# A change to a kernel

A Trainium2 kernel in raw Bass. Each change is traced through the code before it is run; then its result is given, and at the end why.

## The kernel

This version passes the check below. Parts that the changes do not touch are left out, as marked.

~~~python
from contextlib import ExitStack
import concourse.bass as bass
from concourse import mybir
from concourse.alu_op_type import AluOpType as ALU
ACT = mybir.ActivationFunctionType
AX = mybir.AxisListType
F32 = mybir.dt.float32
BF16 = mybir.dt.bfloat16
I32 = mybir.dt.int32
U16 = mybir.dt.uint16
P = 128
U = 16
BIG = float(1 << 20)
EPS = 1e-5
class Phase(ExitStack):
# ... lines 16 to 20 left out
    def zero(self):
        self.nc.clear_and_free_semaphores(self.sems)
        self.nc.all_engine_barrier()
    def sem(self, name):
        self.sems.append(self.nc.alloc_semaphore(f"{name}_{self.number}"))
        return self.sems[-1]
# ... lines 27 to 42 left out
def tick(eng, ticks):
    eng.sem_inc(ticks, 1)
class Shapes:
    def __init__(s, n, d, edges, experts, hid0, gin_hid, hid1):
        s.N, s.D, s.E, s.X = n, d, edges, experts
        s.H0, s.HG, s.H1 = hid0, gin_hid, hid1
        s.NB = -(-n // P)
# ... lines 50 to 52 left out
        bound = (edges + s.NB * (P - 1)) // P
# ... lines 54 to 60 stand in the diff
    c.part = sb("part", [P, 1], F32)
    c.ident = sb("ident", [P, P], F32)
    c.identb = sb("identb", [P, P], BF16)
    c.ones = sb("ones", [P, P], F32)
# ... lines 65 to 71 stand in the diff
        parti = x.enter_context(nc.sbuf_tensor("parti", [P, 1], I32))
# ... lines 73 to 93 left out
def edges(nc, sh, c, dram, src, dst, weight, x):
    NB, EP, NT, D = sh.NB, sh.EP, sh.NT, sh.D
    with Phase(nc) as cx:
        sb = lambda n, s, t: cx.enter_context(nc.sbuf_tensor(n, s, t))
        ps = lambda n, s, t: cx.enter_context(nc.psum_tensor(n, s, t))
        sem = lambda n: cx.sem(n)
# ... lines 100 to 106 left out
        hot = sb("hot", [P, NB, EP], U16)
        scan = sb("scan", [P, 2, EP], F32)
        place = sb("place", [P, EP], F32)
# ... lines 110 to 125 left out
        base0 = sb("before", [P, NB], F32)
# ... lines 127 to 129 left out
        mv = sb("mv", [P, NB, 2], F32)
        sd = sb("sd", [P, NB], F32)
        rs = sb("rs", [P, NB], F32)
        shift = sb("e_shift", [P, NB], F32)
        rest = sb("rest", [P, 2, D], F32)
        psT = ps("psTot", [P, 2, 512], F32)[:, :, 0:NB]
# ... lines 136 to 146 left out
        counted = sem("counted")
# ... lines 148 to 155 left out
        stored = sem("stored")
# ... lines 157 to 159 left out
        scanned, placed = sem("scanned"), sem("e_placed")
# ... lines 161 to 165 left out
        ticks = cx.sem("ticks")
        block = cx.enter_context(nc.Block())
        @block.sync
        def _(s):
# ... lines 170 to 178 left out
            s.dma_start(c.x[0:sh.LAST, NB - 1, :], x[(NB - 1) * P:sh.N, :]).then_inc(xloaded, 16)
            s.dma_start(wt[0:P - 1, :], weight[0:(P - 1) * EP].rearrange("(p t) -> p t", t=EP)).then_inc(wloaded, 16)
            s.dma_start(wt[P - 1:P, 0:sh.ELAST],
# ... lines 182 to 193 stand in the diff
            def low(b):
# ... lines 195 to 207 left out
            def after(ins):
                ins.then_inc(step, 1)
                v.wait_ge(step, n.next())
# ... lines 211 to 315 left out
        def _(a):
# ... lines 317 to 319 left out
            for b in range(NB + 2):
                if b < NB:
                    a.activation(c.xn[:, b, :], c.x[:, b, :], ACT.Identity, bias=shift[:, b:b + 1],
                                 scale=rs[:, b:b + 1]).then_inc(norm_done, 1)
# ... lines 324 to 329 left out
def order_records(nc, sh, c, dram):
    NB, EP = sh.NB, sh.EP
    with Phase(nc) as cx:
        sb = lambda n, s, t: cx.enter_context(nc.sbuf_tensor(f"or_{n}", s, t))
        block_of = sb("block", [P, EP], I32)
        hot = sb("hot", [P, EP], U16)
        one = sb("one", [P, EP], BF16)
        scan = sb("scan", [P, EP], F32)
        place = sb("place", [P, EP], F32)
        placei = sb("placei", [P, EP], I32)
        at = sb("at", [P, 1], I32)
        row = sb("row", [P, 4], F32)
        step, placed, taken, sent, ticks = (cx.sem(n) for n in ("or_step", "or_placed", "or_taken", "or_sent", "or_ticks"))
# ... lines 343 to 348 left out
            def after(ins):
                ins.then_inc(step, 1)
                v.wait_ge(step, n.next())
# ... lines 352 to 382 left out
def spread_rows(nc, sh, c, dram):
    D, NT, ROW = sh.D, sh.NT, sh.ROW
    turns = NT // U
    with Phase(nc) as cx:
        sb = lambda n, s, t: cx.enter_context(nc.sbuf_tensor(n, s, t))
        ps = lambda n, s, t: cx.enter_context(nc.psum_tensor(n, s, t))
        sem = lambda n: cx.sem(n)
        hot = sb("hot1", [P, U, P], BF16)
        hotT = sb("hotT", [P, U, P], BF16)
        pay = sb("pay", [P, U, ROW], F32)
        place = sb("placei", [P, U], I32)
# ... lines 394 to 396 left out
        sent = [sem(f"sent{j}") for j in range(U)]
# ... lines 398 to 403 left out
        ticks = cx.sem("ticks")
# ... lines 405 to 408 left out
            def turn(i, first):
                at = windows_of(nc, s, regs, c.start[0], i, sh.E)
                for j in range(U):
                    if not first:
                        s.wait_ge(key_done, U * i + j - U + 1)
                    s.dma_start(c.rec[:, bass.ds(U * i + j, 1), :],
                                dram.rec[bass.ds(at[j], P), :].rearrange("(p o) f -> p o f", o=1)).then_inc(rec_in[j], 16)
# ... lines 416 to 418 left out
            def turn(i, first):
                for j in range(U):
                    t = U * i + j
                    v.wait_ge(rec_in[j], 16 * i + 16)
                    if not first:
                        v.wait_ge(sent[j], 16 * i)
                    w = bass.ds(t, 1)
                    v.tensor_scalar(hot[:, j, :], c.row[:, :], c.base[0][:, w], c.rec[:, w, 1],
                                    ALU.add, ALU.is_equal).then_inc(hot_done, 1)
                    v.tensor_copy(pay[:, j, D:D + 1], c.rec[:, w, 0])
                    v.tensor_tensor(place[:, j:j + 1], c.rec[:, w, 3], c.skip[:, w], ALU.add).then_inc(key_done, 1)
# ... lines 430 to 449 left out
            def turn(i, first):
                for h in range(0, U, 2):
                    turn_pair(i, first, h)
                    if h:
                        spread_pair(i, first, h - 2)
                    else:
                        if not first:
                            spread_pair(i - 1, False, U - 2)
                        t.load(regs, c.blkno[0][0:1, bass.ds(i * U, U)])
# ... lines 459 to 474 left out
            def turn(i, first):
                for h in range(0, U, 2):
                    copy_pair(i, first, h)
                    if h:
                        scale_pair(i, h - 2)
                    elif not first:
                        scale_pair(i - 1, U - 2)
# ... lines 482 to 485 left out
            def turn(i, first):
                for j in range(U):
                    g.wait_ge(pay_done, U * i + j + 1)
                    tick(g, ticks)
                    g.indirect_dma_start(dram.spread, bass.IndirectOffsetOnAxis(ap=place[:, j:j + 1], axis=0),
                                         pay[:, j, :], None, bounds_check=sh.E - 1, oob_is_err=False).then_inc(sent[j], 16)
# ... lines 492 to 494 left out
def reduce_loop(v, c, blkno, sh, regs, mark, parts, F, psA, summed, added):
    NT, B, LAG = sh.NT, 8, 7
# ... lines 497 to 503 left out
    def turn(i, first):
        for j in range(U):
            mark(i, j)
            if j >= LAG:
                add(j - LAG, U * i + j - LAG)
            elif not first:
                add(U - LAG + j, U * i + j - LAG)
            if j == LAG - 1:
                v.load(regs, blkno[0:1, bass.ds(i * U, U)])
# ... lines 513 to 518 left out
def reduce_rows(nc, sh, c, dram):
    D, NT, ROW = sh.D, sh.NT, sh.ROW
    turns = NT // U
    B = 8
    with Phase(nc) as cx:
        sb = lambda n, s, t: cx.enter_context(nc.sbuf_tensor(n, s, t))
        sem = lambda n: cx.sem(n)
        rows = sb("rows", [P, U, ROW], F32)
        hot = sb("hot2", [P, U, P], F32)
        psA = cx.enter_context(nc.psum_tensor("psA", [P, B, 512], F32))
        row_in = [sem(f"row_in{j}") for j in range(U)]
# ... lines 530 to 533 left out
        ticks = cx.sem("ticks")
# ... lines 535 to 537 left out
            def turn(i, first):
                at = windows_of(nc, eng, regs, c.start[1], i, sh.E)
                for j in range(half, U, 2):
                    if not first:
                        eng.wait_ge(summed, U * i + j - U + 1)
                    eng.dma_start(rows[:, j, :], dram.spread[bass.ds(at[j], P), :]).then_inc(row_in[j], 16)
# ... lines 544 to 562 left out
            def turn(i, first):
                for j in range(U):
                    t.wait_ge(hot_done, U * i + j + 1)
                    if not first or j >= B:
                        t.wait_ge(added, U * i + j - B + 1)
                    t.matmul(psA[:, j % B, 0:D], hot[:, j, :], rows[:, j, 0:D], start=True, stop=True).then_inc(summed, 1)
# ... lines 569 to 573 left out
        r.c, r.sh = c, sh
# ... lines 575 to 587 left out
    D, NB = sh.D, sh.NB
    KC = D // P
    with Phase(nc) as cx:
        sb = lambda n, s, t: cx.enter_context(nc.sbuf_tensor(n, s, t))
        ps = lambda n, s, t: cx.enter_context(nc.psum_tensor(n, s, t))
        sem = lambda n: cx.sem(n)
        wt = sb("w0", [P, 2 * KC, D], F32)
        bias = sb("b0", [P, D], F32)
        xin = sb("l_in", [P, 2, 2 * D], F32)
        xT = sb("l_inT", [P, 2, 2 * D], F32)
        psT = ps("l_psT", [P, 2, 512], F32)
        psO = ps("l_psO", [P, 2, 512], F32)
        w_in = sem("w_in")
        copied = sem("copied")
        turned = sem("turned")
        xT_done = sem("xT_done")
        out_done = sem("out_done")
        step = sem("l_step")
        ticks = cx.sem("ticks")
# ... lines 607 to 669 left out
def flat(ap):
    return ap.rearrange("p o d -> p (o d)")
class Mlp:
    def __init__(m, nc, cx, c, name, kc, hc, o, func):
        sb = lambda n, s, t: cx.enter_context(nc.sbuf_tensor(f"{name}_{n}", s, t))
        ps = lambda n, s, t: cx.enter_context(nc.psum_tensor(f"{name}_{n}", s, t))
        sem = lambda n: cx.sem(f"{name}_{n}")
# ... lines 677 to 681 left out
        m.xin = sb("xin", [P, 2, kc * P], F32)
        m.xT = sb("xT", [P, 2, kc * P], F32)
        m.hT = sb("hT", [P, 2, hc * P], F32)
        m.psT = ps("psT", [P, 2, 512], F32)
        m.psH = ps("psH", [P, 2, m.banks * 512], F32)
        m.psO = ps("psO", [P, 2, 512], F32)
        m.w_in = sem("w_in")
        m.ready = sem("ready")
        m.turned = sem("turned")
        m.xT_done = sem("xT_done")
# ... lines 692 to 695 left out
    def tensor(m, t, nb, w_wait, per_ready=1):
# ... lines 697 to 700 left out
        def turn(b, j):
            t.wait_ge(m.ready, b + 1)
            t.wait_ge(m.xT_done, b + 1)
            for k in range(m.kc):
                ins = t.transpose(m.psT[:, j, k * P:(k + 1) * P], m.xin[:, j, k * P:(k + 1) * P], m.ident[:, :])
            ins.then_inc(m.turned, 1)
# ... lines 707 to 729 left out
    def scalar(m, a, nb, after=None):
# ... lines 731 to 754 left out
    NB, D = sh.NB, sh.D
    with Phase(nc) as cx:
        norm, added = cx.sem("ns_norm"), cx.sem("ns_added")
# ... lines 758 to 778 left out
    X = val.shape[-1]
# ... lines 780 to 790 left out
    D, X = sh.D, sh.X
    KC = D // P
    cap = float(-(-sh.N * 5 // (4 * X)))
    with Phase(nc) as cx:
        sb = lambda n, s, t: cx.enter_context(nc.sbuf_tensor(n, s, t))
        ps = lambda n, s, t: cx.enter_context(nc.psum_tensor(n, s, t))
        sem = lambda n: cx.sem(n)
# ... lines 798 to 803 left out
        down = sb("down", [P, 1, X], F32)
        hot = [sb(f"r_hot{q}", [P, 1, X], F32) for q in range(2)]
        key = sb("r_key", [P, 1, X], F32)
        cop = sb("r_cop", [P, 1, X], F32)
        tmp = sb("r_tmp", [P, 1, 1], F32)
        best = sb("r_best", [P, 1, 2], F32)
        num = sb("r_num", [P, 2], F32)
        psM = ps("psM", [P, KC, P], F32)
        psR = ps("psR", [P, 512], F32)
        w_in, summed, mean_done, logits, step, to_exp, exp_done = (
            sem(n) for n in ("rw_in", "r_summed", "r_mean", "r_logits", "r_step", "r_to_exp", "r_exp"))
        ticks = cx.sem("ticks")
# ... lines 816 to 841 left out
            def after(ins):
                ins.then_inc(step, 1)
                v.wait_ge(step, n.next())
# ... lines 845 to 875 left out
def ffn0(nc, sh, c, w1, b1, w2, b2):
    D, NB, X, H = sh.D, sh.NB, sh.X, sh.H0
    KC, HC = D // P, H // P
    with Phase(nc) as cx:
        sb = lambda n, s, t: cx.enter_context(nc.sbuf_tensor(n, s, t))
        sem = lambda n: cx.sem(n)
# ... lines 882 to 885 left out
        ticks = cx.sem("ticks")
# ... lines 887 to 939 left out
def residual0(nc, sh, c, gamma, beta):
    D, NB = sh.D, sh.NB
    G = 5
    groups = [(a, min(a + G, NB)) for a in range(0, NB, G)]
    with Phase(nc) as cx:
        sb = lambda n, s, t: cx.enter_context(nc.sbuf_tensor(n, s, t))
        sem = lambda n: cx.sem(n)
# ... lines 947 to 949 left out
        w_in, shifted, norm, scaled, moved, new = (sem(n) for n in ("g_in", "shifted", "normed", "scaled", "moved", "new"))
# ... lines 951 to 957 left out
        def _(a):
            a.wait_ge(shifted, 2)
            for z, (lo, hi) in enumerate(groups):
                for b in range(lo, hi):
                    a.activation(c.xn[:, b, :], c.xn[:, b, :], ACT.Identity, bias=shift[:, b:b + 1],
                                 scale=c.rs[:, b:b + 1]).then_inc(norm, 1)
# ... lines 964 to 972 left out
        def _(v):
# ... lines 974 to 977 left out
            def scale(z):
# ... lines 979 to 999 left out
def table1(nc, sh, c, table, eps1):
    D, NB, NT = sh.D, sh.NB, sh.NT
    G = 5
    with Phase(nc) as cx:
        scale = cx.enter_context(nc.sbuf_tensor("t_scale", [P, 2], F32))
        rs1 = cx.enter_context(nc.sbuf_tensor("t_rs", [P, NB], F32))
        shift = cx.enter_context(nc.sbuf_tensor("t_shift", [P, NB], F32))
        norm, stored, eps_in, scaled = (cx.sem(n) for n in ("t_norm", "t_stored", "t_eps_in", "t_scaled"))
# ... lines 1008 to 1034 left out
class Gather:
    def __init__(m, nc, cx, c, sh, name, table, F, sums):
        sb = lambda n, s, t: cx.enter_context(nc.sbuf_tensor(f"{name}_{n}", s, t))
        sem = lambda n: cx.sem(f"{name}_{n}")
        m.c, m.sh, m.table, m.F, m.sums = c, sh, table, F, sums
        m.H, m.B = U // 2, 4
        m.turns = sh.NT // U
# ... lines 1042 to 1052 stand in the diff
    def issue(m, g):
        def turn(i, first):
            for j in range(U):
                if not first:
                    g.wait_ge(m.summed, U * i + j - U + 1)
                if j % m.H == 0:
                    g.wait_ge(m.ready, 2 * i + j // m.H + 1)
                tick(g, m.ticks)
                g.indirect_dma_start(m.rows[:, j, :], None, m.table,
                                     bass.IndirectOffsetOnAxis(ap=m.idx[:, j:j + 1], axis=0)).then_inc(m.row_in[j], 16)
        loop(g, m.turns, turn)
    def window(m, t, i, j):
# ... lines 1065 to 1069 left out
        t.matmul(m.psA[:, j % m.B, 0:m.F], m.hot[:, j, :], m.rows[:, j, :], start=True, stop=True).then_inc(m.summed, 1)
    def prepare(m, v, i, h):
        H, c = m.H, m.c
        w = bass.ds(U * i + H * h, H)
        if not (isinstance(i, int) and i == 0):
# ... lines 1075 to 1081 stand in the diff
        v.wait_ge(m.summed, U * i + j + 1)
        if not (isinstance(i, int) and i == 0 and j == 0):
            v.wait_ge(m.added, U * i + j)
        a = flat(m.sums[:, bass.ds(blk, 1), :])
        v.tensor_tensor(a, m.psA[:, j % m.B, 0:m.F], a, ALU.add).then_inc(m.added, 1)
# ... lines 1087 to 1093 stand in the diff
    KC, HC = D // P, H // P
    with Phase(nc) as cx:
        sb = lambda n, s, t: cx.enter_context(nc.sbuf_tensor(f"g1_{n}", s, t))
        ps = lambda n, s: cx.enter_context(nc.psum_tensor(f"g1_{n}", s, F32))
        sem = lambda n: cx.sem(f"g1_{n}")
        m = Gather(nc, cx, c, sh, "g1", table, D, c.xn)
        wa, wb, wc = sb("wa", [P, KC, H], F32), sb("wb", [P, HC, H], F32), sb("wc", [P, HC, H], F32)
        ba, bb = sb("ba", [P, HC], F32), sb("bb", [P, HC], F32)
        scale = sb("scale", [P, 2], F32)
# ... lines 1103 to 1109 stand in the diff
        block = cx.enter_context(nc.Block())
        @block.sync
        def _(s):
            reg = s.alloc_register("sp_g1")
            with nc.allow_non_contiguous_dma(reason="a few hundred biases"):
                s.dma_start(wa[:, :, :], w1a.rearrange("(k p) n -> p k n", p=P)).then_inc(w_in, 16)
# ... lines 1116 to 1120 left out
            def store(i):
# ... lines 1122 to 1124 left out
                s.dma_start(table2[bass.ds(blk * P, P), :], out[:, :]).then_inc(stored, 16)
            with s.Fori(2, NB + 2) as i:
                store(i)
            s.wait_ge(stored, 16 * NB)
        @block.gpsimd
        def _(g):
# ... lines 1131 to 1138 stand in the diff
                    ins = t.transpose(psT[:, k * P:(k + 1) * P], xin[:, k * P:(k + 1) * P], c.ident[:, :])
                ins.then_inc(turned, 1)
            def first(i, z):
                if z == 0:
                    t.wait_ge(xT_done, i)
# ... lines 1144 to 1174 left out
            def turn(i):
                for j in range(U):
                    m.window(t, i, j)
                    if not (isinstance(i, int) and i < 2):
                        network(i, j)
# ... lines 1180 to 1185 left out
        def _(a):
            reg = a.alloc_register("ac_g1")
            a.wait_ge(w_in, 80)
            a.wait_ge(scaled, 1)
            def network(i):
# ... lines 1191 to 1205 left out
                if not (isinstance(i, int) and i == 2):
                    a.wait_ge(stored, 16 * i - 32)
                a.copy(out[:, :], psO[:, :]).then_inc(out_done, 1)
                a.activation(flat(c.agg[:, bass.ds(blk, 1), :]), psO[:, :], ACT.Copy, scale=scale[:, 1:2]).then_inc(kept, 1)
            network(2)
            with a.Fori(3, NB + 2) as i:
                network(i)
# ... lines 1213 to 1222 stand in the diff
            for j in range(m.H, U):
                m.add(v, regs, i - 1, j)
        v.load(regs, m.c.blkno[0][0:1, bass.ds(i * U, U)])
        if after and not (isinstance(i, int) and i < 3):
            after(i - 1)
# ... lines 1228 to 1235 stand in the diff
    for j in range(m.H, U):
        m.add(v, regs, m.turns - 1, j)
    if after:
        after(m.turns - 1)
        after(m.turns)
def gather_gin2(nc, sh, c, table, b2a, w2b, b2b):
    D, NB, H = sh.D, sh.NB, sh.HG
    HC = H // P
    with Phase(nc) as cx:
        sb = lambda n, s, t: cx.enter_context(nc.sbuf_tensor(f"g2_{n}", s, t))
        ps = lambda n, s: cx.enter_context(nc.psum_tensor(f"g2_{n}", s, F32))
        sem = lambda n: cx.sem(f"g2_{n}")
# ... lines 1248 to 1250 left out
        psT, psO = ps("psT", [P, 512]), ps("psO", [P, 512])
        names = ("w_in", "picked", "turned", "act", "down", "taken", "step")
        w_in, picked, turned, act, down, taken, step = (sem(n) for n in names)
# ... lines 1254 to 1256 left out
        def _(s):
            with nc.allow_non_contiguous_dma(reason="a few hundred biases"):
                s.dma_start(w[:, :, :], w2b.rearrange("(k p) n -> p k n", p=P)).then_inc(w_in, 16)
                s.dma_start(bh[:, :], b2a.rearrange("(h p) -> p h", p=P)).then_inc(w_in, 16)
                s.dma_start(bo[:, :], b2b.partition_broadcast(P)).then_inc(w_in, 16)
        @block.gpsimd
        def _(g):
# ... lines 1264 to 1273 stand in the diff
                    ins = t.transpose(psT[:, k * P:(k + 1) * P], hin[:, k * P:(k + 1) * P], c.ident[:, :])
# ... lines 1275 to 1288 left out
            def turn(i):
                for j in range(U):
                    m.window(t, i, j)
                    if not (isinstance(i, int) and i < 2):
                        network(i, j)
# ... lines 1294 to 1297 left out
        def _(a):
            reg = a.alloc_register("ac_g2")
# ... lines 1300 to 1315 left out
        @block.vector
# ... lines 1317 to 1323 stand in the diff
                x = flat(c.x[:, bass.ds(blk, 1), :])
                v.wait_ge(down, i - 1)
                v.tensor_tensor(x, psO[:, 0:D], x, ALU.add).then_inc(taken, 1)
                v.wait_ge(taken, i + 1)
                v.tensor_tensor(x, x, bo[:, :], ALU.add).then_inc(step, 1)
# ... lines 1329 to 1344 stand in the diff
        xT = sb("x_inT", [P, 2, D], F32)
        S = [P, NB, X]
        lg, cop, key = sb("x_lg", S, F32), sb("x_cop", S, F32), sb("x_key", S, F32)
        hot = [sb(f"x_hot{q}", S, F32) for q in range(2)]
        down = sb("x_down", S, F32)
        best = sb("x_best", [P, NB, 2], F32)
        tmp = sb("x_tmp", [P, NB, 1], F32)
        wts = sb("x_wts", [P, NB, 2], F32)
        first = sb("x_first", S, F32)
        valid = sb("x_valid", [P, NB], F32)
        ends, nt = sb("x_ends", [P, X], F32), sb("x_nt", [P, X], F32)
# ... lines 1356 to 1361 stand in the diff
        eno = sb("x_eno", [P, MT], F32)
        bpart = sb("x_bpart", [sh.X, 3, D], BF16)
        brest = sb("x_brest", [sh.X, 2, D], F32)
        psT = ps("x_psT", [P, 2, 512], F32)
# ... lines 1366 to 1377 stand in the diff
            s.dma_start(wgt[:, :, :], wg.rearrange("(k p) n -> p k n", p=P)).then_inc(w_in, 16)
            s.dma_start(bgt[:, :], bg.partition_broadcast(P)).then_inc(w_in, 16)
# ... lines 1380 to 1385 stand in the diff
            s.dma_start(dram.bias.rearrange("q e n -> e q n"), bpart[:, :, :]).then_inc(bout, 16)
            s.wait_ge(bout, 16)
# ... lines 1388 to 1394 stand in the diff
            s.wait_ge(e_in, 32 * X)
        @block.gpsimd
        def _(g):
            g.iota(numi[:, :], [[P, NB]], base=1, channel_multiplier=1).then_inc(iota_done, 1)
            g.iota(tni[:, :], [[1, MT]], base=0, channel_multiplier=0).then_inc(iota_done, 1)
# ... lines 1400 to 1413 stand in the diff
            t.sem_inc(lg_done, 2)
            t.wait_ge(w_in, 32)
            def turn(b, j):
                t.wait_ge(copied, b + 1)
                t.wait_ge(xT_done, b + 1)
                for k in range(KC):
                    ins = t.transpose(psT[:, j, k * P:(k + 1) * P], xin[:, j, k * P:(k + 1) * P], c.ident[:, :])
                ins.then_inc(turned, 1)
# ... lines 1422 to 1435 left out
            t.wait_ge(marked, 1)
# ... lines 1437 to 1442 stand in the diff
            a.wait_ge(b_in, 16)
# ... lines 1444 to 1454 left out
        def _(v):
            n = Count()
            def after(ins):
                ins.then_inc(step, 1)
                v.wait_ge(step, n.next())
# ... lines 1460 to 1463 left out
            v.tensor_tensor(bpart[:, 2, :], brest[:, 1, :], bpart[:, 1, :], ALU.subtract).then_inc(bsplit, 2)
# ... lines 1465 to 1478 stand in the diff
                v.wait_ge(lg_done, b + 3)
                v.tensor_tensor(flat(lg[:, bass.ds(b, 1), :]), psG[:, j, 0:X], bgt[:, :], ALU.add).then_inc(added, 1)
# ... lines 1481 to 1485 left out
            v.nop().then_inc(to_exp, 1)
            vb = valid[:, :].rearrange("p (b o) -> p b o", o=1).to_broadcast(S)
            after(v.tensor_tensor(key[:, :, :], hot[0][:, :, :], hot[1][:, :, :], ALU.add))
            v.tensor_tensor(key[:, :, :], key[:, :, :], vb, ALU.mult).then_inc(marked, 1)
            v.wait_ge(exp_done, 1)
# ... lines 1491 to 1501 stand in the diff
            after(v.memset(first[:, 0, :], 0.0))
# ... lines 1503 to 1511 left out
            ntb = nt[:, :].rearrange("p (o e) -> p o e", o=1).to_broadcast(S)
            after(v.scalar_tensor_tensor(first[:, :, :], ntb, 128.0, first[:, :, :], ALU.mult, ALU.add))
            after(v.tensor_scalar(valid[:, :], valid[:, :], -BIG, BIG, ALU.mult, ALU.add))
# ... lines 1515 to 1551 stand in the diff
            for j in range(R):
                body(j, j, j == 0)
            with eng.Fori(1, MT // R - 1) as i:
                for j in range(R):
                    body(R * i + j, j, False)
            for j in range(R):
                body(MT - R + j, j, False)
        def pairs_before(n, j):
            return 16 * (n // 2) if isinstance(n, int) else 8 * (n - j) + 16 * (j // 2)
        @block.sync
# ... lines 1562 to 1574 stand in the diff
            regs = [t.alloc_register(f"pe_e{k}") for k in range(R + 1)]
            expert = lambda k: t.snap(regs[k], min_val=0, max_val=X - 1)
            def turn(n, j):
                t.wait_ge(row_in[j], 16 * (n // R) + 16 if isinstance(n, int) else 4 * (n - j) + 16)
                if not (isinstance(n, int) and n == 0):
                    t.wait_ge(xT_done, n)
                for k in range(KC):
                    ins = t.transpose(psX[:, k * P:(k + 1) * P], rows[:, j, k * P:(k + 1) * P], c.ident[:, :])
                ins.then_inc(xturn, 1)
# ... lines 1584 to 1608 left out
            def tile(n, j, first):
                if j == 0:
                    t.load(regs, c.tile_expert[0:1, bass.ds(n, R + 1)])
                if first:
                    turn(0, 0)
                first_product(n, j)
                if not (isinstance(n, int) and n == MT - 1):
                    turn(n + 1, (j + 1) % R)
                if not first:
                    second_product(n - 1, j - 1, expert(j))
# ... lines 1619 to 1621 left out
        def _(a):
            reg = a.alloc_register("ac_e")
# ... lines 1624 to 1628 left out
            def tile(n, j, first):
                if first:
                    copy(0, 0)
                a.load([reg], c.tile_expert[0:1, bass.ds(n + 1, 1)])
                e = a.snap(reg, min_val=0, max_val=X - 1)
                if not (isinstance(n, int) and n < 2):
                    a.wait_ge(down, n - 1)
                for q in range(2):
                    a.wait_ge(up, 2 * n + q + 1)
                    for f in range(4 * q, 4 * q + 4):
                        ins = a.activation(hT[:, j % 2, f * P:(f + 1) * P], psH[:, q, (f % 4) * P:(f % 4 + 1) * P],
                                           ACT.Gelu, bias=c.eb1[:, bass.ds(e, 1), f])
                    ins.then_inc(act, 1)
                if not (isinstance(n, int) and n == MT - 1):
                    copy(n + 1, j + 1)
# ... lines 1644 to 1652 stand in the diff
                if not (isinstance(n, int) and n < 2):
                    v.wait_ge(up, 2 * n - 2)
                    tick(v, ticks)
# ... lines 1656 to 1674 stand in the diff
                    stage(0, 0)
                    stage(1, 1)
                if not (isinstance(n, int) and n >= MT - 2):
                    stage(n + 2, j)
                finish(n, j)
# ... lines 1680 to 1694 stand in the diff
class Names:
    pass
def program(nc, x, src, dst, weight, gw, gb, wr, br, f1, fb1, f2, fb2, gamma, beta, w1a, b1a, w1b, b1b, w2a, b2a,
            w2b, b2b, eps1, eps2, wg, bg, ew1, eb1, ew2, eb2, out):
    sh = Shapes(x.shape[0], x.shape[1], src.shape[0], wr.shape[1], f1.shape[2], w1a.shape[1], ew1.shape[2])
    c, dram = Names(), Names()
    def scratch(name, shape, dt):
# ... lines 1702 to 1708 stand in the diff
    dram.bias = scratch("bias_parts", [3, sh.X, sh.D], BF16)
    with ExitStack() as ctx:
        sb = lambda n, s, t: ctx.enter_context(nc.sbuf_tensor(n, s, t))
        constants(nc, sh, c, ctx)
        c.x = sb("x", [P, sh.NB, sh.D], F32)
        c.mv = sb("mv_x", [P, sh.NB, 2], F32)
        c.st = sb("st_x", [P, sh.NB, 6], F32)
        c.rs = sb("rs_x", [P, sh.NB], F32)
        c.gate = sb("gate0", [P, 2], F32)
# ... lines 1718 to 1723 stand in the diff
            with ExitStack() as windows:
# ... lines 1725 to 1733 left out
                with nc.sbuf_tensor("xs", [P, sh.NB, 3, sh.D], BF16) as xs:
# ... lines 1735 to 1778 left out
~~~

## The check

Each version is built for the chip and then run in the instruction-level simulator with its race detector on. The run must end, and the outputs must be finite and agree with the reference within bounds. A version can fail by a data race, a semaphore race, a deadlock, NaN or inf, wrong values, a read of memory that it has not written, or a refusal by the build. The simulator fills memory that was never written with NaN and refuses most reads of bytes that still belong to an earlier tile.

## Change 1, to the kernel above

~~~diff
--- before.py
+++ after.py
@@ -54,7 +54,6 @@
         s.NT = -(-bound // U) * U
         s.MT = -(-((2 * n + experts * (P - 1)) // P) // 4) * 4
         s.ROW = d + 1
-        s.PAY = d + 1 + experts
 def constants(nc, sh, c, ctx):
     sb = lambda n, s, t: ctx.enter_context(nc.sbuf_tensor(n, s, t))
     c.row = sb("row", [P, P], F32)
@@ -65,7 +64,7 @@
     c.onesb = sb("onesb", [P, P], BF16)
     c.tri = sb("tri", [P, P], F32)
     c.partrow = sb("partrow", [P, P], F32)
-    c.zero = sb("zero", [P, 320], F32)
+    c.zero = sb("zero", [P, 256], F32)
     c.eps = sb("eps", [P, 1], F32)
     with Phase(nc) as x:
         rowi = x.enter_context(nc.sbuf_tensor("rowi", [P, P], I32))
@@ -182,12 +181,10 @@
                         weight[(P - 1) * EP:sh.E].rearrange("(p t) -> p t", p=1)).then_inc(wloaded, 16)
             s.dma_start(dram.spread[sh.E:sh.E + P, :], padrow[:, :]).then_inc(stored, 16)
             s.dma_start(dram.rec[P * EP:P * EP + P, :], padrec[:, :]).then_inc(stored, 16)
-            for t in range(sh.MT):
-                s.dma_start(dram.disp[t * P:(t + 1) * P, :], c.zero[:, 0:sh.PAY]).then_inc(stored, 16)
             s.wait_ge(recs, 1)
             s.dma_start(dram.rec[0:P * EP, :].rearrange("(p t) f -> p (t f)", t=EP),
                         rec[:, :, :].rearrange("p t f -> p (t f)")).then_inc(stored, 16)
-            s.wait_ge(stored, 16 * (3 + sh.MT))
+            s.wait_ge(stored, 48)
         @block.gpsimd
         def _(g):
             g.iota(ti[:, :], [[1, NT]], base=0, channel_multiplier=0).then_inc(iota_done, 1)
@@ -1042,11 +1039,13 @@
         m.rows = sb("grows", [P, U, F], F32)
         m.hot = sb("hot", [P, U, P], F32)
         m.idx = sb("idx", [P, U], I32)
+        m.psK = cx.enter_context(nc.psum_tensor(f"{name}_psK", [P, 512], F32))
         m.psA = cx.enter_context(nc.psum_tensor(f"{name}_psA", [P, m.B, 512], F32))
         m.row_in = [sem(f"row_in{j}") for j in range(U)]
         m.ready = sem("ready")
         m.summed = sem("summed")
         m.added = sem("added")
+        m.counted = sem("counted")
         m.ticks = sem("ticks")
         bound = (sh.E + sh.NB * (P - 1)) // P
         assert all(-(-bound * (k + 1) // sh.NB) <= U * (k + 2) for k in range(sh.NB)) and m.turns == sh.NB + 1
@@ -1075,7 +1074,7 @@
             v.wait_ge(m.summed, U * i - U + H * h + H)
         v.tensor_copy(m.idx[:, H * h:H * h + H], c.idx[:, w])
         key = c.krel[:, w].rearrange("p (h o) -> p h o", o=1).to_broadcast([P, H, P])
-        row = c.row[:, :].rearrange("p (o k) -> p o k", o=1).to_broadcast([P, H, P])
+        row = m.psK[:, 0:P].rearrange("p (o k) -> p o k", o=1).to_broadcast([P, H, P])
         v.tensor_tensor(m.hot[:, H * h:H * h + H, :], row, key, ALU.is_equal).then_inc(m.ready, 1)
     def add(m, v, regs, i, j):
         blk = v.snap(regs[j], min_val=0, max_val=m.sh.NB - 1)
@@ -1087,7 +1086,8 @@
     def turns_of(m, eng, turn):
         turn(0)
         turn(1)
-        with eng.Fori(2, m.turns) as i:
+        turn(2)
+        with eng.Fori(3, m.turns) as i:
             turn(i)
 def gather_gin1(nc, sh, c, table, table2, w1a, b1a, w1b, b1b, w2a, eps2):
     D, NB, H = sh.D, sh.NB, sh.HG
@@ -1103,7 +1103,8 @@
         xin = sb("xin", [P, D], F32)
         xT, h1T, h2T = sb("xT", [P, D], F32), sb("h1T", [P, H], F32), sb("h2T", [P, H], F32)
         out = sb("out", [P, H], F32)
-        psT, ps1, ps2, psO = ps("psT", [P, 512]), ps("ps1", [P, 512]), ps("ps2", [P, 512]), ps("psO", [P, 512])
+        ps1, ps2, psO = ps("ps1", [P, 512]), ps("ps2", [P, 512]), ps("psO", [P, 512])
+        psT = ps2
         w_in, eps_in, scaled, picked = sem("w_in"), sem("eps_in"), sem("scaled"), sem("picked")
         turned, xT_done, up1, act1, up2, act2 = (sem(n) for n in ("turned", "xT_done", "up1", "act1", "up2", "act2"))
         down, out_done, kept, stored = (sem(n) for n in ("down", "out_done", "kept", "stored"))
@@ -1131,8 +1132,9 @@
             m.issue(g)
         @block.tensor
         def _(t):
-            t.wait_ge(w_in, 80)
             def rows_in(i):
+                if isinstance(i, int) and i == 2:
+                    t.wait_ge(w_in, 80)
                 t.wait_ge(picked, i - 1)
                 t.wait_ge(xT_done, i - 1)
                 for k in range(KC):
@@ -1213,10 +1215,11 @@
         @block.vector
         def _(v):
             regs = [v.alloc_register(f"ve_g1_{j}") for j in range(U)]
-            v.wait_ge(eps_in, 16)
-            v.tensor_scalar(scale[:, 1:2], scale[:, 0:1], 1.0, None, ALU.add).then_inc(scaled, 1)
-            gather_sums(v, m, regs)
-def gather_sums(v, m, regs, after=None):
+            def late():
+                v.wait_ge(eps_in, 16)
+                v.tensor_scalar(scale[:, 1:2], scale[:, 0:1], 1.0, None, ALU.add).then_inc(scaled, 1)
+            gather_sums(v, m, regs, late=late)
+def gather_sums(v, m, regs, after=None, late=None):
     def turn(i):
         m.prepare(v, i, 0)
         if not (isinstance(i, int) and i == 0):
@@ -1228,8 +1231,12 @@
         m.prepare(v, i, 1)
         for j in range(m.H):
             m.add(v, regs, i, j)
+    v.tensor_copy(m.psK[:, 0:P], m.c.row[:, :]).then_inc(m.counted, 1)
+    v.wait_ge(m.counted, 1)
     turn(0)
     turn(1)
+    if late:
+        late()
     turn(2)
     with v.Fori(3, m.turns) as i:
         turn(i)
@@ -1264,10 +1271,11 @@
             m.issue(g)
         @block.tensor
         def _(t):
-            t.wait_ge(w_in, 48)
             t.sem_inc(act, 1)
             t.sem_inc(taken, 2)
             def rows_in(i):
+                if isinstance(i, int) and i == 2:
+                    t.wait_ge(w_in, 48)
                 t.wait_ge(picked, i - 1)
                 t.wait_ge(act, i - 1)
                 for k in range(HC):
@@ -1317,7 +1325,6 @@
         def _(v):
             regs = [v.alloc_register(f"ve_g2_{j}") for j in range(U)]
             reg = v.alloc_register("ve_g2")
-            v.wait_ge(w_in, 48)
             def after(i):
                 v.load([reg], c.order[0][0:1, bass.ds(i, 1)])
                 blk = v.snap(reg, min_val=0, max_val=NB - 1)
@@ -1329,16 +1336,16 @@
                 v.wait_ge(step, i - 1)
                 tick(v, m.ticks)
                 v.bn_stats(flat(c.st[:, bass.ds(blk, 1), :]), x).then_inc(root.measured, 1)
-            gather_sums(v, m, regs, after)
+            gather_sums(v, m, regs, after, lambda: v.wait_ge(w_in, 48))
             root.vector(v)
 def gate1(nc, sh, c, dram, wg, bg, eb1, eb2, ew1):
-    D, NB, X, MT, PAY = sh.D, sh.NB, sh.X, sh.MT, sh.PAY
-    KC = D // P
+    D, NB, X, MT = sh.D, sh.NB, sh.X, sh.MT
+    KC, G = D // P, 5
     with Phase(nc) as cx:
         sb = lambda n, s, t: cx.enter_context(nc.sbuf_tensor(n, s, t))
         ps = lambda n, s, t: cx.enter_context(nc.psum_tensor(n, s, t))
         sem = lambda n: cx.sem(n)
-        pay = sb("x_pay", [P, NB, PAY], F32)
+        pay = sb("x_pay", [P, NB, D], F32)
         wgt = sb("wg", [P, KC, X], F32)
         bgt = sb("bg", [P, X], F32)
         xin = sb("x_in", [P, 2, D], F32)
@@ -1356,6 +1363,13 @@
         nti = sb("x_nti", [P, X], I32)
         place = sb("x_place", [P, 2, NB, 1], F32)
         placei = sb("x_placei", [P, 2, NB], I32)
+        high = sb("x_high", [P, 2, NB, 1], F32)
+        lane = sb("x_lane", [P, 2, NB, 1], F32)
+        lanes = sb("x_lanes", [P, 2, NB, P], F32)
+        tiles = sb("x_tiles", [P, 2, NB, MT], F32)
+        slots = sb("x_slots", [P, 2, NB, 2, MT], F32)
+        owner = sb("x_owner", [P, MT], F32)
+        spare = sb("x_spare", [P, 1], F32)
         num = sb("x_num", [P, NB], F32)
         numi = sb("x_numi", [P, NB], I32)
         tno, tni = sb("x_tno", [P, MT], F32), sb("x_tni", [P, MT], I32)
@@ -1366,12 +1380,13 @@
         psG = ps("x_psG", [P, 2, 512], F32)
         psR = ps("x_psR", [P, 512], F32)
         psW = ps("x_psW", [P, 512], F32)
+        psI = ps("x_psI", [P, 512], F32)
         names = ("x_w_in", "x_b_in", "x_copied", "x_turned", "x_xT", "x_lgd", "x_added", "x_norm", "x_step", "x_marked",
                  "x_ranked", "x_to_exp", "x_exp", "x_iota", "x_placed", "x_sent", "x_stored", "x_bsplit", "x_bout")
         (w_in, b_in, copied, turned, xT_done, lg_done, added, norm, step, marked, ranked, to_exp, exp_done, iota_done,
          placed, sent, stored, bsplit, bout) = (sem(n) for n in names)
         e_in = sem("x_e_in")
-        ticks = cx.sem("ticks")
+        laned, owned = sem("x_laned"), sem("x_owned")
         block = cx.enter_context(nc.Block())
         @block.sync
         def _(s):
@@ -1380,6 +1395,10 @@
             s.dma_start(brest[:, 0, :], eb2).then_inc(b_in, 16)
             s.dma_start(dram.acc[0:NB * P, :].rearrange("(b p) d -> p b d", p=P), c.x[:, :, :]).then_inc(stored, 16)
             s.dma_start(dram.acc[NB * P:(NB + 1) * P, :], c.zero[:, 0:D]).then_inc(stored, 16)
+            for z in range(0, NB, G):
+                s.wait_ge(norm, z + G)
+                s.dma_start(dram.tok[z * P:(z + G) * P, :].rearrange("(b p) d -> p b d", p=P),
+                            pay[:, z:z + G, :]).then_inc(stored, 16)
             for e in range(X):
                 s.dma_start(c.e1[:, e, :, :], ew1[e, :, :].rearrange("(k p) n -> p k n", p=P)).then_inc(e_in, 16)
             s.wait_ge(bsplit, 5)
@@ -1388,7 +1407,7 @@
             for q in range(3):
                 s.dma_start(c.eb[q:q + 1, :], dram.bias[q:q + 1, :, :].rearrange("q e n -> q (e n)")).then_inc(bout, 16)
             s.wait_ge(bout, 64)
-            s.wait_ge(stored, 32)
+            s.wait_ge(stored, 32 + 16 * (NB // G))
             with nc.allow_non_contiguous_dma(reason="the biases as columns"):
                 for e in range(X):
                     s.dma_start(c.eb1[:, e, :], eb1[e, :].rearrange("(f p) -> p f", p=P)).then_inc(e_in, 16)
@@ -1400,14 +1419,8 @@
             def one(b, j):
                 g.wait_ge(norm, b + 1)
                 g.wait_ge(turned, b + 1)
-                g.tensor_copy(xin[:, j, :], flat(pay[:, bass.ds(b, 1), 0:D])).then_inc(copied, 1)
+                g.tensor_copy(xin[:, j, :], flat(pay[:, bass.ds(b, 1), :])).then_inc(copied, 1)
             pairs(g, NB, one)
-            g.wait_ge(placed, 2)
-            for b in range(NB):
-                for q in range(2):
-                    g.indirect_dma_start(dram.disp, bass.IndirectOffsetOnAxis(ap=placei[:, q, b:b + 1], axis=0),
-                                         pay[:, b, :], None, bounds_check=MT * P - 1, oob_is_err=False).then_inc(sent, 16)
-            g.wait_ge(sent, 32 * NB)
         @block.tensor
         def _(t):
             t.sem_inc(turned, 2)
@@ -1437,6 +1450,12 @@
             t.matmul(psR[:, 0:NB * X], c.tri[:, :], key[:, :, :].rearrange("p b e -> p (b e)"), start=True, stop=True)
             t.matmul(psW[:, 0:NB * X], c.ones[:, :], key[:, :, :].rearrange("p b e -> p (b e)"), start=True,
                      stop=True).then_inc(ranked, 1)
+            for q in range(2):
+                t.wait_ge(laned, q + 1)
+                for b in range(NB):
+                    ins = t.matmul(psI[:, 0:2 * MT], lanes[:, q, b, :], slots[:, q, b, :, :].rearrange("p o m -> p (o m)"),
+                                   start=(q == 0 and b == 0), stop=(q == 1 and b == NB - 1))
+            ins.then_inc(owned, 1)
         @block.scalar
         def _(a):
             a.sem_inc(xT_done, 2)
@@ -1465,14 +1484,12 @@
             v.wait_ge(iota_done, 2)
             v.tensor_copy(tno[:, :], tni[:, :])
             after(v.tensor_copy(num[:, :], numi[:, :]))
-            after(v.memset(pay[:, :, D:], 0.0))
-            v.tensor_copy(pay[:, :, D], num[:, :])
             for e in range(X):
                 v.memset(down[:, :, e:e + 1], float(X - e))
             after(v.tensor_scalar(valid[:, :], num[:, :], float(sh.N), None, ALU.is_le))
             with v.Fori(0, NB) as b:
                 w = bass.ds(b, 1)
-                v.tensor_scalar(flat(pay[:, w, 0:D]), flat(c.x[:, w, :]), c.mv[:, w, 0], c.rs[:, w],
+                v.tensor_scalar(flat(pay[:, w, :]), flat(c.x[:, w, :]), c.mv[:, w, 0], c.rs[:, w],
                                 ALU.subtract, ALU.mult).then_inc(norm, 1)
             v.wait_ge(w_in, 32)
             def logits(b, j):
@@ -1491,11 +1508,6 @@
             after(v.tensor_scalar(tmp[:, :, 0], wts[:, :, 1], 1.0, None, ALU.add))
             after(v.reciprocal(wts[:, :, 0], tmp[:, :, 0]))
             after(v.tensor_tensor(wts[:, :, 1], wts[:, :, 1], wts[:, :, 0], ALU.mult))
-            wb = [wts[:, :, q:q + 1].to_broadcast(S) for q in range(2)]
-            after(v.tensor_tensor(cop[:, :, :], hot[0][:, :, :], wb[0], ALU.mult))
-            after(v.tensor_tensor(down[:, :, :], hot[1][:, :, :], wb[1], ALU.mult))
-            v.tensor_tensor(pay[:, :, D + 1:], cop[:, :, :], down[:, :, :], ALU.add).then_inc(placed, 1)
-            v.wait_ge(placed, 1)
             v.wait_ge(ranked, 1)
             tot = psW[:, 0:NB * X].rearrange("p (b e) -> p b e", e=X)
             rank = psR[:, 0:NB * X].rearrange("p (b e) -> p b e", e=X)
@@ -1515,37 +1527,52 @@
             for q in range(2):
                 after(v.tensor_tensor(cop[:, :, :], hot[q][:, :, :], first[:, :, :], ALU.mult))
                 after(v.tensor_reduce(place[:, q, :, :], cop[:, :, :], AX.X, ALU.add))
-                after(v.tensor_tensor(placei[:, q, :], place[:, q, :, 0], valid[:, :], ALU.add))
-            v.nop().then_inc(placed, 1)
+                after(v.tensor_tensor(place[:, q, :, 0], place[:, q, :, 0], valid[:, :], ALU.add))
+                after(v.tensor_copy(placei[:, q, :], place[:, q, :, 0]))
+                after(v.tensor_scalar(placei[:, q, :], placei[:, q, :], 7, None, ALU.logical_shift_right))
+                after(v.tensor_copy(high[:, q, :, 0], placei[:, q, :]))
+                after(v.scalar_tensor_tensor(lane[:, q, :, :], high[:, q, :, :], -128.0, place[:, q, :, :], ALU.mult, ALU.add))
+                rowb = c.row[:, :].rearrange("p (o k) -> p o k", o=1).to_broadcast([P, NB, P])
+                v.tensor_tensor(lanes[:, q, :, :], rowb, lane[:, q, :, :].to_broadcast([P, NB, P]), ALU.is_equal)
+                tb = tno[:, :].rearrange("p (o m) -> p o m", o=1).to_broadcast([P, NB, MT])
+                after(v.tensor_tensor(tiles[:, q, :, :], tb, high[:, q, :, :].to_broadcast([P, NB, MT]), ALU.is_equal))
+                nb = num[:, :].rearrange("p (b o) -> p b o", o=1).to_broadcast([P, NB, MT])
+                v.tensor_tensor(slots[:, q, :, 0, :], tiles[:, q, :, :], nb, ALU.mult)
+                wb = wts[:, :, q:q + 1].to_broadcast([P, NB, MT])
+                v.tensor_tensor(slots[:, q, :, 1, :], tiles[:, q, :, :], wb, ALU.mult).then_inc(laned, 1)
             after(v.memset(eno[:, :], 0.0))
             for e in range(X):
                 after(v.scalar_tensor_tensor(eno[:, :], tno[:, :], ends[:, e:e + 1], eno[:, :], ALU.is_ge, ALU.add))
             v.memset(c.tile_expert[:, 0:1], 0)
             v.tensor_scalar(c.tile_expert[:, 1:MT + 1], eno[:, :], float(X - 1), None, ALU.min)
+            after(v.tensor_scalar(spare[:, :], c.part[:, :], float(sh.N), None, ALU.add))
+            v.wait_ge(owned, 1)
+            v.tensor_copy(c.tok_w[:, :], psI[:, MT:2 * MT])
+            after(v.tensor_scalar(owner[:, :], psI[:, 0:MT], -1.0, 0.0, ALU.add, ALU.max))
+            v.tensor_copy(c.tok_at[:, :], owner[:, :])
+            after(v.tensor_scalar(tno[:, :], psI[:, 0:MT], 0.0, spare[:, 0:1], ALU.is_equal, ALU.mult))
+            v.tensor_tensor(c.tok_to[:, :], owner[:, :], tno[:, :], ALU.add)
 def experts1(nc, sh, c, dram, ew2, out):
-    D, X, H, MT, PAY = sh.D, sh.X, sh.H1, sh.MT, sh.PAY
+    D, X, H, MT = sh.D, sh.X, sh.H1, sh.MT
     KC, HC = D // P, H // P
     R = 4
     with Phase(nc) as cx:
         sb = lambda n, s, t: cx.enter_context(nc.sbuf_tensor(n, s, t))
         ps = lambda n, s, t: cx.enter_context(nc.psum_tensor(n, s, t))
         sem = lambda n: cx.sem(n)
-        rows = sb("e_rows", [P, R, PAY], F32)
+        rows = sb("e_rows", [P, R, D], F32)
         xT = sb("e_xT", [P, 2, D], F32)
         w1 = sb("e_w1", [P, 2, KC, H], F32)
         hT = sb("e_hT", [P, 2, H], F32)
         y = sb("e_y", [P, 2, D], F32)
-        spare = sb("e_spare", [P, 1], F32)
-        no = sb("e_no", [P, 2, 2], F32)
-        noi = sb("e_noi", [P, 2], I32)
         psX = ps("e_psX", [P, 512], F32)
         psH = ps("e_psH", [P, 2, 512], F32)
         psY = ps("e_psY", [P, 2, 512], F32)
         e_in = sem("e_in")
         row_in = [sem(f"e_row_in{j}") for j in range(R)]
         sent = [sem(f"e_sent{j}") for j in range(2)]
-        names = ("e_xturn", "e_xT_done", "e_up", "e_act", "e_w1_done", "e_down", "e_y", "e_no_d", "e_final", "e_ready")
-        xturn, xT_done, up, act, w1_done, down, y_done, no_done, final, ready = (sem(n) for n in names)
+        names = ("e_xturn", "e_xT_done", "e_up", "e_act", "e_w1_done", "e_down", "e_y", "e_final")
+        xturn, xT_done, up, act, w1_done, down, y_done, final = (sem(n) for n in names)
         ticks = cx.sem("ticks")
         block = cx.enter_context(nc.Block())
         def tiles(eng, body):
@@ -1562,13 +1589,9 @@
         def _(s):
             for e in range(X):
                 s.dma_start(c.e2[:, e, :, :], ew2[e, :, :].rearrange("(h p) n -> p h n", p=P)).then_inc(e_in, 16)
-            def tile(t, j, first):
-                if not (isinstance(t, int) and t < R):
-                    s.wait_ge(y_done, t - R + 1)
-                s.dma_start(rows[:, j, :], dram.disp[bass.ds(t * P, P), :]).then_inc(row_in[j], 16)
-            tiles(s, tile)
             s.wait_ge(final, 2)
-            s.dma_start(out, dram.acc[0:sh.N, :]).then_inc(final, 16)
+            s.dma_start(out.rearrange("n d -> (n d)").rearrange("(p f) -> p f", p=P),
+                        dram.acc[0:sh.N, :].rearrange("n d -> (n d)").rearrange("(p f) -> p f", p=P)).then_inc(final, 16)
             s.wait_ge(final, 18)
         @block.tensor
         def _(t):
@@ -1644,9 +1667,7 @@
             tiles(a, tile)
         @block.vector
         def _(v):
-            reg, ahead = v.alloc_register("ve_e"), v.alloc_register("ve_ahead")
-            v.tensor_scalar(spare[:, :], c.part[:, :], float(sh.N), None, ALU.add).then_inc(ready, 1)
-            v.wait_ge(ready, 1)
+            ahead = v.alloc_register("ve_ahead")
             def stage(n, j):
                 v.load([ahead], c.tile_expert[0:1, bass.ds(n + 1, 1)])
                 e = v.snap(ahead, min_val=0, max_val=X - 1)
@@ -1656,19 +1677,10 @@
                 v.tensor_copy(w1[:, j % 2, :, :].rearrange("p k h -> p (k h)"),
                               c.e1[:, bass.ds(e, 1), :, :].rearrange("p o k h -> p (o k h)")).then_inc(w1_done, 1)
             def finish(n, j):
-                v.load([reg], c.tile_expert[0:1, bass.ds(n + 1, 1)])
-                e = v.snap(reg, min_val=0, max_val=X - 1)
                 if not (isinstance(n, int) and n < 2):
                     v.wait_ge(sent[j % 2], pairs_before(n, j))
-                v.wait_ge(xturn, n + 1)
-                v.tensor_scalar(no[:, j % 2, 0:1], rows[:, j, D:D + 1], 0.0, spare[:, 0:1], ALU.is_equal,
-                                ALU.mult).then_inc(no_done, 1)
-                v.tensor_scalar(no[:, j % 2, 1:2], rows[:, j, D:D + 1], -1.0, 0.0, ALU.add, ALU.max).then_inc(no_done, 1)
-                v.wait_ge(no_done, 3 * n + 2)
-                v.tensor_tensor(noi[:, j % 2:j % 2 + 1], no[:, j % 2, 0:1], no[:, j % 2, 1:2], ALU.add).then_inc(no_done, 1)
-                v.wait_ge(no_done, 3 * n + 3)
                 v.wait_ge(down, n + 1)
-                v.tensor_scalar(y[:, j % 2, :], psY[:, j % 2, 0:D], rows[:, j, bass.ds(e + D + 1, 1)], None,
+                v.tensor_scalar(y[:, j % 2, :], psY[:, j % 2, 0:D], c.tok_w[:, bass.ds(n, 1)], None,
                                 ALU.mult).then_inc(y_done, 1)
             def tile(n, j, first):
                 if first:
@@ -1680,15 +1692,22 @@
             tiles(v, tile)
         @block.gpsimd
         def _(g):
-            def tile(n, j, first):
+            def fetch(n):
+                if n >= R:
+                    g.wait_ge(xturn, n - R + 1)
+                g.indirect_dma_start(rows[:, n % R, :], None, dram.tok,
+                                     bass.IndirectOffsetOnAxis(ap=c.tok_at[:, n:n + 1], axis=0)).then_inc(row_in[n % R], 16)
+            for n in range(R):
+                fetch(n)
+            for n in range(MT):
                 g.wait_ge(y_done, n + 1)
-                if not first:
-                    g.wait_ge(sent[1 - j % 2], pairs_before(n + 1, j + 1))
-                tick(g, ticks)
-                g.indirect_dma_start(dram.acc, bass.IndirectOffsetOnAxis(ap=noi[:, j % 2:j % 2 + 1], axis=0), y[:, j % 2, :], None,
-                                     bounds_check=(sh.NB + 1) * P - 1, oob_is_err=True,
-                                     compute_op=ALU.add).then_inc(sent[j % 2], 16)
-            tiles(g, tile)
+                if n:
+                    g.wait_ge(sent[1 - n % 2], 16 * ((n + 1) // 2))
+                g.indirect_dma_start(dram.acc, bass.IndirectOffsetOnAxis(ap=c.tok_to[:, n:n + 1], axis=0), y[:, n % 2, :],
+                                     None, bounds_check=(sh.NB + 1) * P - 1, oob_is_err=True,
+                                     compute_op=ALU.add).then_inc(sent[n % 2], 16)
+                if n + R < MT:
+                    fetch(n + R)
             for j in range(2):
                 g.wait_ge(sent[j], 8 * MT)
             g.sem_inc(final, 2)
@@ -1702,7 +1721,7 @@
         return nc.dram_tensor(name, shape, dt, kind="Internal").ap()
     dram.rec = scratch("records", [P * sh.EP + P, 4], F32)
     dram.spread = scratch("spread_rows", [sh.E + P, sh.ROW], F32)
-    dram.disp = scratch("dispatched", [sh.MT * P, sh.PAY], F32)
+    dram.tok = scratch("tokens", [sh.NB * P, sh.D], F32)
     dram.t1 = scratch("table1", [sh.NB * P, sh.D], F32)
     dram.t2 = scratch("table2", [sh.NB * P, sh.HG], F32)
     dram.acc = scratch("sums", [(sh.NB + 1) * P, sh.D], F32)
@@ -1718,6 +1737,9 @@
         c.expert = sb("expert0", [P, 2], I32)
         c.colsum = sb("colsum", [P, sh.D], F32)
         c.tile_expert = sb("tile_expert", [P, 1 + sh.MT], I32)
+        c.tok_at = sb("token_from", [P, sh.MT], I32)
+        c.tok_to = sb("token_to", [P, sh.MT], I32)
+        c.tok_w = sb("token_weight", [P, sh.MT], F32)
         with ExitStack() as low:
             sl = lambda n, s, t: low.enter_context(nc.sbuf_tensor(n, s, t))
             c.xn = sl("xn", [P, sh.NB, sh.D], F32)
~~~

### Trace

**Step 1. Hunks, in order.**
- `Shapes`: PAY goes. `c.zero` shrinks from 320 to 256 columns.
- `edges`: the zeroing of `dram.disp` goes and the `stored` target becomes 48.
- `Gather`: new PSUM tensor `psK`, new semaphore `counted`. `prepare` compares against `psK`.
- `turns_of`: turn 2 is peeled.
- `gather_gin1`: `psT = ps2`, and the `w_in` wait moves into `rows_in(2)`. The scale computation moves to `late`.
- `gather_gin2`: the `w_in` waits of PE and VectorE move.
- `gate1`: `pay` is D wide and is stored to `dram.tok`. A matmul into `psI` builds slot-to-token tables, and the scatter to `disp` goes.
- `experts1`: gathers from `dram.tok`. `no`, `noi`, `spare` and `reg` go. The gpsimd loop is fully unrolled and the output copy is flattened.
- `program`: `dram.tok`, `c.tok_at`, `c.tok_to` and `c.tok_w` are added.

**Step 2. `c.zero` and `stored`.** The printed use is `c.zero[:, 0:D]`. `xin` in the linear phase is 2·D wide and is turned through PSUM slots of 512 columns, so D = 256 is the natural reading and 256 columns suffice. In `edges` the remaining stores are padrow, padrec and rec: 3·16 = 48, equal to the new target.

**Step 3. `psK`.** Who writes it before `prepare`? `v.tensor_copy(m.psK[:, 0:P], m.c.row[:, :]).then_inc(m.counted, 1)`, then `v.wait_ge(m.counted, 1)`, both ahead of `turn(0)`. The write is fp32. In `prepare` the key stays in SBUF, so there is only one PSUM tensor input; the Trainium skill's PSUM page warns that a second would read as zeros. Only VectorE touches that bank. Banks in gin1: psK 1, psA 4, ps1, ps2, psO = 8 of 8. In gin2: 1 + 4 + 2 = 7 as printed.

**Step 4. `psT = ps2`.** Could transposes for i+1 overwrite second-layer results ScalarE still reads, or the second product overwrite psT before its copy? For one i: transposes, then `first(i, 0)` waits `xT_done, i`, so psT has been copied before any later product of that network. The second product comes behind that on the same queue. The product into psO contracts over all of h2T, so it needs every act2 of this network. If it is issued within turn i, transposes of turn i+1 stand behind that wait. Lines 1144 to 1174 are left out, so its place is not visible; nothing printed contradicts it. No accumulation group spans the two uses.

**Step 5. Moved waits.** `isinstance(i, int) and i == 2` needs turn 2 outside the loop, and `turn(2)` is now peeled, with `network` skipped for i < 2. So PE meets `w_in` before its first weights. Vector's `late` runs between `turn(1)` and `turn(2)`. ScalarE waits `scaled, 1` before `network(2)`. Can vector stall earlier on ScalarE? Turns 0 and 1 need only gathers and PE windows, and PE runs no network there, so no cycle appears. In gin2 `after` first runs in turn 3, past the wait.

**Step 6. Tokens to DRAM.** Sync waits `norm, z + G`, for z = 0 then 5. The last trip needs z + 5 ≤ NB, so is NB a multiple of 5? The assertion `m.turns == sh.NB + 1` fits 20000 edges with NB = 10, but the sizes are not printed. With NB = 10: norm 5, then 10, two stores, and `stored` 32 + 32 = 64 as waited. With NB not a multiple of 5, the last group would run past NB; no printed line settles this. Vector's norm loop precedes its `w_in` wait, and the loads it needed earlier are issued first by sync, so sync blocking on `norm` closes no cycle.

**Step 7. Slot arithmetic.** Position 300: `placei` = 300, shifted by 7 gives 2, high = 2.0, lane = 300 − 256 = 44. The shift runs on int32 with an integer immediate, raw-bit on VectorE, exact. Padded tokens carry BIG = 2^20, tile at least 8192, which matches no `tno` entry. Every dependent read follows an `after`: place, placei, high, lane, tiles. `lanes` is issued before the waited `tiles`; both slots halves precede or carry `laned`, and VectorE's queue is strict FIFO.

**Step 8. The `psI` group.** out[lane, n] = sum over p of lanes[p, lane]·slots[p, n], with 2·MT columns. Start only at q = 0, b = 0; stop at q = 1, b = NB − 1. Nothing else writes that bank, so no flag clears it between. gate1 uses 2 + 2 + 1 + 1 + 1 = 7 banks. Each slot receives one nonzero product, so num (at most 128·NB) is exact. A NaN weight in a padded row would spread through 0·NaN, but its weights come from finite normalised rows, provided the padded rows of `c.x` are filled, as the store of all `c.x` to `dram.acc` also needs.

**Step 9. Tables.** num = 128b + p + 1, so owner = 128b + p, the row `tok` was stored at. Empty slot: owner = max(−1, 0) = 0, weight 0, target N + p, below (NB + 1)·P. `tno` is overwritten only after its readers have been waited on. `v.wait_ge(owned, 1)` guards psI. `spare` has its own `after`. The tables are read in the next phase.

**Step 10. experts1 gathers.** fetch 0 to 3 go at once. n = 4 needs `xturn` 1, issued after y_done 1. `turn(n)` waits 16·(n//4) + 16: tile 4 waits 32, and row_in[0] has 16 + 16. Only PE reads `rows` now, since `finish` takes `c.tok_w`, so `xturn` is enough for reuse. For y_done n+1, PE transposes up to row n+2; rows to n+3 are already fetched. The last fetch is n = MT − 1. No deadlock follows.

**Step 11. Scatter-adds.** The accumulate page demands waiting on earlier accumulates. n = 1 waits sent[0] ≥ 16; n = 2 waits sent[1] ≥ 16; n = 3 waits sent[0] ≥ 32. Each add waits for its predecessor. Final counts are 8·MT each. `finish` waits `pairs_before`, 16·(n//2), before rewriting y. The dropped `tick` has no waiter printed.

**Step 12. Output.** N·256 divides by 128, and both sides have the same flat order. Sync waits `final, 2` first and `18` after.

**Step 13. Weighing.** No fault is established. Open points are NB being a multiple of 5 and the unseen network lines. The riskiest new access is psT on the ps2 bank; its first half is closed by `t.wait_ge(xT_done, i)`, and its second rests on the psO product's need for act2. The forecast is a pass.

Verdict before the run: it passes the check (chance of passing: 80 in 100).

### Result

The version passed the check. It also gave the right result on a Trainium2 chip.

## Why change 1 passed

A near version deadlocked:

~~~text
DeadlockException: Deadlock detected!
simulate(): machine quiescent with 5 timeline(s) still parked — deadlock:
  Core 0: ACT waits for DVE, DVE waits for PE, PE waits for ACT.
  The program has branches, so an instruction said to be still to come may never run.
  Core 0: ACT is stuck at I-6492 (TensorLoad, kernel.py:1193): g1_scaled_5900 (Sem123) is 0 and must be >= 1. DVE I-7037 (TensorScalarPtr, kernel.py:1220) would add 1, but comes 11 instructions after I-7006, where DVE is stuck.
[cut]
~~~

From that version to this one:

~~~diff
--- before.py
+++ after.py
@@ -1236,7 +1236,7 @@
     turn(0)
     turn(1)
-    turn(2)
     if late:
         late()
+    turn(2)
     with v.Fori(3, m.turns) as i:
         turn(i)
~~~

The easiest place to break was the moved computation of `scale`. `late` holds the only `scaled` increment printed, and ScalarE waits `a.wait_ge(scaled, 1)` before `network(2)`. PE runs `network(i, j)` inside its window loop from turn 2 on, so it needs ScalarE there. VectorE's `turn(2)` adds PE's windows: for i = 2 and U = 16 its first-half adds wait for `summed` 33 to 40. The scale must therefore be issued before the sixth of those adds, since PE enters `rows_in(2)` at j = 4, when `summed` is 37.

The placement `turn(1)`, then `late()`, then `turn(2)` does that. Turns 0 and 1 run no network on PE, so VectorE reaches `late` without ScalarE.

The near version placed `late()` after `turn(2)`. Its message gives the cycle: ACT waits for DVE on `g1_scaled_5900` at 0, DVE for PE, PE for ACT. I-7037, which would add the 1, comes 11 instructions after I-7006, where DVE is stuck. I-7006 is likely one of the first-half adds of turn 2, and PE's wait is likely on `picked`, which `rows_in(2)` waits for before `xT_done` and which no printed line of another engine increments; the cut message names neither. The rule, from code and message: an increment must not stand behind a wait that needs its own waiter to move. Before the change, the `scaled` increment preceded `gather_sums` altogether.

The trace in hindsight. Step 5 decided it. It places `late` between `turn(1)` and `turn(2)` and shows that VectorE needs nothing from ScalarE before that. Step 13 nonetheless ranks the shared `psT` and `ps2` bank as the riskiest access; the near run points to the order of step 5. Recounted: `stored` 48, banks 8, 7 and 7, `xturn` 1 for row 4, and accumulate waits 16, 16 and 32 agree with the code. Step 4 rested on left-out network lines, step 6 on a guessed NB = 10, and step 8 on unseen filling of padded rows. The pass settles, for this test, that the group stores do not hang and that the bank sharing is ordered in the simulator. The chip gave the right result.

To carry over. When a start-up computation is moved into a pipelined loop on one engine, find the first turn whose waits need an engine that waits on that computation, and check that the increment is issued before that turn.
